# A change to a kernel

A Trainium2 kernel in Tile. Each change is traced through the code before it is run; then its result is given, and at the end why.

## The inputs

The reference program's inputs, by name, type and shape:

~~~text
x: float32 [16, 64, 64, 128]
L0_conv_wf0: float32 [128, 128]
L0_conv_uf0: float32 [128, 128]
L0_conv_bf0: float32 [128]
L0_conv_wf1: float32 [128, 128]
L0_conv_uf1: float32 [128, 128]
L0_conv_bf1: float32 [128]
L0_conv_wi: float32 [128, 128]
L0_conv_ui: float32 [128, 128]
L0_conv_bi: float32 [128]
L0_conv_wo: float32 [128, 128]
L0_conv_uo: float32 [128, 128]
L0_conv_bo: float32 [128]
L0_conv_wc: float32 [128, 128]
L0_conv_uc: float32 [128, 128]
L0_conv_bc: float32 [128]
L1_conv_in_w: float32 [512, 128]
L1_conv_conv_w: float32 [256, 4]
L1_conv_conv_b: float32 [256]
L1_conv_x_w: float32 [40, 256]
L1_conv_dt_w: float32 [256, 8]
L1_conv_dt_b: float32 [256]
L1_conv_A_log: float32 [256, 16]
L1_conv_D: float32 [256]
L1_conv_out_w: float32 [128, 256]
~~~

## The kernel

This version passes the check below.

~~~python
from contextlib import ExitStack
import concourse.bass as bass
import concourse.tile as tile
from concourse import mybir
from concourse._compat import with_exitstack
from concourse.masks import make_identity
F32 = mybir.dt.float32
AF = mybir.ActivationFunctionType
ALU = mybir.AluOpType
PSUM = bass.MemoryType.PSUM
DRAM = bass.MemoryType.DRAM
P = 128
B, HH, WW, C = 16, 64, 64, 128
L = HH * WW
GROUP = 4
GN_EPS = 1e-5
DI, NS, RANK, TAPS = 256, 16, 8, 4
NH = DI // P
NDBL = RANK + 2 * NS
T = 512
NCH = L // T
PAD = TAPS - 1
NB = T // P
HB = B // 2
GI = P // HB
def bc(ap, axis, n):
    ap = ap.unsqueeze(axis)
    shape = list(ap.shape)
    shape[axis] = n
    return ap.to_broadcast(shape)
@with_exitstack
def conv_preact_kernel(ctx: ExitStack, tc: tile.TileContext, a: dict):
    nc = tc.nc
    x, out = a["x"], a["out"]
    const = ctx.enter_context(tc.tile_pool(name="const", bufs=1))
    dram = ctx.enter_context(tc.tile_pool(name="dram", bufs=1, space=DRAM))
    x1 = dram.tile([B * L, C], F32, name="x1")
    ident = const.tile([P, P], F32, name="ident")
    make_identity(nc, ident)
    eps = const.tile([P, 1], F32, name="eps")
    nc.vector.memset(eps, GN_EPS)
    gavg = const.tile([P, P // GROUP, GROUP], F32, name="gavg")
    gsum = const.tile([P, P // GROUP], F32, name="gsum")
    nc.vector.tensor_reduce(
        gsum, ident.rearrange("p (g k) -> p g k", k=GROUP), mybir.AxisListType.X, ALU.add
    )
    nc.vector.tensor_scalar_mul(gavg, bc(gsum, 2, GROUP), 1.0 / GROUP)
    gavg = gavg.rearrange("p g k -> p (g k)")
    def group_norm(pool, psum, mv, n, tag):
        pm = psum.tile([P, n], F32, name=f"pm_{tag}", tag="misc")
        nc.tensor.matmul(pm, lhsT=gavg, rhs=mv[:, :, 0], start=True, stop=True)
        mean = pool.tile([P, n], F32, name=f"mean_{tag}", tag="gn_mean")
        nc.vector.tensor_copy(mean, pm)
        dev = pool.tile([P, n], F32, name=f"dev_{tag}", tag="gn_dev")
        nc.vector.tensor_sub(dev, mv[:, :, 0], mean)
        sq = pool.tile([P, n], F32, name=f"sq_{tag}", tag="gn_sq")
        nc.vector.tensor_mul(sq, dev, dev)
        nc.vector.tensor_add(sq, sq, mv[:, :, 1])
        pv = psum.tile([P, n], F32, name=f"pv_{tag}", tag="misc")
        nc.tensor.matmul(pv, lhsT=gavg, rhs=sq, start=True, stop=True)
        std = pool.tile([P, n], F32, name=f"std_{tag}", tag="gn_std")
        nc.scalar.activation(std, pv, AF.Sqrt, bias=eps)
        scale = pool.tile([P, n], F32, name=f"scale_{tag}", tag="gn_scale")
        nc.vector.reciprocal(scale, std)
        shift = pool.tile([P, n], F32, name=f"shift_{tag}", tag="gn_shift")
        nc.vector.scalar_tensor_tensor(shift, mean, -1.0, scale, ALU.mult, ALU.mult)
        return scale, shift
    layer0(tc, a, const, ident, group_norm, x, x1)
    layer1(tc, a, const, ident, group_norm, x1, out)
def layer0(tc, a, const, ident, group_norm, x, x1):
    nc = tc.nc
    gates = ["f0", "f1", "i", "o", "c"]
    with ExitStack() as ctx:
        wp = ctx.enter_context(tc.tile_pool(name="l0w", bufs=1))
        xp = ctx.enter_context(tc.tile_pool(name="l0x", bufs=8))
        gp = ctx.enter_context(tc.tile_pool(name="l0g", bufs=2))
        psum = ctx.enter_context(tc.tile_pool(name="l0p", bufs=3, space=PSUM))
        SB = 8
        mv = wp.tile([P, B, 2], F32, name="mv")
        for b in range(B):
            stats = gp.tile([P, NCH, 6], F32, name=f"stats_{b}", tag="stats")
            xb = x[b].rearrange("h w c -> (h w) c").rearrange("(p n) c -> p n c", p=P)
            for q in range(L // P // SB):
                xs = xp.tile([P, SB, C], F32, name=f"xs_{b}_{q}", tag="xs", bufs=4)
                nc.sync.dma_start(xs, xb[:, q * SB : (q + 1) * SB, :])
                for g in range(SB // NB):
                    pt = psum.tile([P, T], F32, name=f"ps_{b}_{q}_{g}", tag="misc")
                    for j in range(NB):
                        nc.tensor.transpose(pt[:, j * P : (j + 1) * P], xs[:, g * NB + j, :], ident)
                    nc.vector.bn_stats(stats[:, q * (SB // NB) + g, :], pt)
            nc.vector.bn_aggr(mv[:, b, :], stats.rearrange("p n s -> p (n s)"))
        w_sb = wp.tile([P, 5, C], F32, name="w_sb")
        u_sb = wp.tile([P, 5, C], F32, name="u_sb")
        b_sb = wp.tile([P, 5], F32, name="b_sb")
        for n, g in enumerate(gates):
            nc.scalar.dma_start(w_sb[:, n, :], a[f"L0_conv_w{g}"])
            nc.scalar.dma_start(u_sb[:, n, :], a[f"L0_conv_u{g}"])
            nc.scalar.dma_start(b_sb[:, n : n + 1], a[f"L0_conv_b{g}"].unsqueeze(1))
        scale, shift = group_norm(wp, psum, mv, B, "l0")
        state = {}
        for w in range(2):
            for s in "hc":
                for par in range(2):
                    t = wp.tile([P, HH + 1, HB], F32, name=f"{s}_{w}_{par}")
                    nc.vector.memset(t, 0.0)
                    state[s, w, par] = t
        def rows_of(t, w, k, i, m):
            return bass.AP(
                t.tensor,
                t.offset + w * HB * L * C + i * (WW - 1) * C + k * C,
                [[(WW - 1) * C, m], [L * C, HB], [1, C]],
            )
        def blocks_of(n):
            return [(g, min(GI, n - g * GI)) for g in range(-(-n // GI))]
        def load(k, w):
            lo, hi = max(0, k - (WW - 1)), min(HH - 1, k)
            n = hi - lo + 1
            nm = f"{k}_{w}"
            xl = xp.tile([P, T // P, C], F32, name=f"xl_{nm}", tag="xl")
            for g, m in blocks_of(n):
                nc.sync.dma_start(xl[: m * HB, g, :], rows_of(x, w, k, lo + g * GI, m))
            pt = psum.tile([P, T], F32, name=f"pt_{nm}", tag="misc")
            for g, m in blocks_of(n):
                r = m * HB
                nc.tensor.transpose(pt[:, g * P : g * P + r], xl[:r, g, :], ident[:r, :r])
            xn = gp.tile([P, HH, HB], F32, name=f"xn_{nm}", tag="xn", bufs=3)
            xv = xn[:, :n, :]
            nc.vector.tensor_mul(
                xv,
                pt[:, : n * HB].rearrange("p (i b) -> p i b", b=HB),
                bc(scale[:, w * HB : (w + 1) * HB], 1, n),
            )
            nc.vector.tensor_add(xv, xv, bc(shift[:, w * HB : (w + 1) * HB], 1, n))
            return k, w, lo, n, nm, xl, xv
        def cell(loaded):
            k, w, lo, n, nm, _, xv = loaded
            cols = n * HB
            hp, cp = state["h", w, (k + 1) % 2], state["c", w, (k + 1) % 2]
            hn, cn = state["h", w, k % 2], state["c", w, k % 2]
            up, left = slice(lo, lo + n), slice(lo + 1, lo + 1 + n)
            hs = gp.tile([P, HH, HB], F32, name=f"hs_{nm}", tag="hs")
            nc.vector.tensor_add(hs[:, :n, :], hp[:, up, :], hp[:, left, :])
            rec = [hp[:, up, :], hp[:, left, :]] + [hs[:, :n, :]] * 3
            act = []
            for gi, g in enumerate(gates):
                pg = psum.tile([P, T], F32, name=f"pg_{g}_{nm}", tag="gate", bufs=5)
                pgv = pg[:, :cols]
                nc.tensor.matmul(pgv, lhsT=w_sb[:, gi, :], rhs=xv, start=True, stop=False)
                nc.tensor.matmul(pgv, lhsT=u_sb[:, gi, :], rhs=rec[gi], start=False, stop=True)
                ag = gp.tile([P, HH, HB], F32, name=f"a_{g}_{nm}", tag=f"a_{g}")
                agv = ag[:, :n, :]
                nc.scalar.activation(
                    agv.rearrange("p i b -> p (i b)"),
                    pgv,
                    AF.Tanh if g == "c" else AF.Sigmoid,
                    bias=b_sb[:, gi : gi + 1],
                )
                act.append(agv)
            f0, f1, it, ot, cand = act
            nc.gpsimd.tensor_mul(f0, f0, cp[:, up, :])
            nc.vector.tensor_mul(f1, f1, cp[:, left, :])
            nc.vector.tensor_mul(it, it, cand)
            nc.vector.tensor_add(f0, f0, f1)
            nc.vector.tensor_add(cn[:, left, :], f0, it)
            nc.scalar.activation(cand, cn[:, left, :], AF.Tanh)
            nc.vector.tensor_mul(hn[:, left, :], ot, cand)
        def store(loaded):
            k, w, lo, n, nm, xl, _ = loaded
            hv = state["h", w, k % 2][:, lo + 1 : lo + 1 + n, :].rearrange("p i b -> p (i b)")
            ph = psum.tile([P, T // P, C], F32, name=f"ph_{nm}", tag="misc")
            for g, m in blocks_of(n):
                r = m * HB
                nc.tensor.transpose(ph[:r, g, :], hv[:, g * P : g * P + r], ident)
            full = n // GI
            if full:
                nc.vector.tensor_add(xl[:, :full, :], ph[:, :full, :], xl[:, :full, :])
            if n % GI:
                r = (n % GI) * HB
                nc.vector.tensor_add(xl[:r, full, :], ph[:r, full, :], xl[:r, full, :])
            for g, m in blocks_of(n):
                nc.scalar.dma_start(rows_of(x1, w, k, lo + g * GI, m), xl[: m * HB, g, :])
        steps = [(k, w) for k in range(HH + WW - 1) for w in range(2)]
        before, now = None, load(*steps[0])
        for n in range(len(steps)):
            after = load(*steps[n + 1]) if n + 1 < len(steps) else None
            cell(now)
            if before:
                store(before)
            before, now = now, after
        store(before)
def layer1(tc, a, const, ident, group_norm, x1, out):
    nc = tc.nc
    with ExitStack() as ctx:
        wp = ctx.enter_context(tc.tile_pool(name="l1w", bufs=1))
        xp = ctx.enter_context(tc.tile_pool(name="l1x", bufs=2))
        gp = ctx.enter_context(tc.tile_pool(name="l1g", bufs=2))
        cp = ctx.enter_context(tc.tile_pool(name="l1c", bufs=2))
        vp = ctx.enter_context(tc.tile_pool(name="l1v", bufs=1))
        sp = ctx.enter_context(tc.tile_pool(name="l1s", bufs=2))
        dp = ctx.enter_context(tc.tile_pool(name="l1d", bufs=3, space=DRAM))
        psum = ctx.enter_context(tc.tile_pool(name="l1p", bufs=1, space=PSUM))
        def halves(name, n):
            t = wp.tile([P, NH, n], F32, name=f"{name}_sb")
            src = a[f"L1_conv_{name}"]
            if len(src.shape) == 1:
                src = src.unsqueeze(1)
            nc.scalar.dma_start(t, src.rearrange("(h p) n -> p h n", p=P))
            return t
        in_wT = wp.tile([P, 2 * DI], F32, name="in_wT")
        nc.scalar.dma_start(in_wT, a["L1_conv_in_wT"])
        dt_wT = wp.tile([RANK, DI], F32, name="dt_wT")
        nc.scalar.dma_start(dt_wT, a["L1_conv_dt_wT"])
        x_wT = halves("x_wT", NDBL)
        out_wT = halves("out_wT", C)
        conv_b = halves("conv_b", 1)
        dt_b, dvec = halves("dt_b", 1), halves("D", 1)
        amat = halves("A_log", NS)
        nc.scalar.activation(amat, amat, AF.Exp)
        nc.vector.tensor_scalar_mul(amat, amat, -1.0)
        wk = wp.tile([P, TAPS, DI], F32, name="wk")
        cw = sp.tile([P, NH, T], F32, name="cw", tag="hc", bufs=4)
        cwv = cw.rearrange("p h t -> p (h t)")[:, : DI * TAPS]
        cw_src = a["L1_conv_conv_w"]
        nc.scalar.dma_start(cwv, bass.AP(cw_src.tensor, cw_src.offset, [[0, P], [1, DI * TAPS]]))
        for k in range(TAPS):
            nc.vector.tensor_mul(
                wk[:, k, :], in_wT[:, :DI], cwv.rearrange("p (d k) -> p k d", k=TAPS)[:, k, :]
            )
        xT = []
        for i in range(2):
            t = vp.tile([P, L + 2 * PAD], F32, name=f"xT{i}")
            nc.vector.memset(t[:, :PAD], 0.0)
            nc.vector.memset(t[:, PAD + L :], 0.0)
            xT.append(t)
        yf = vp.tile([P, L // P, DI], F32, name="yf")
        carry = wp.tile([P, 2, NH, NS], F32, name="carry")
        def tokens(t, b, c):
            r = b * L + c * T
            return t[r : r + T, :].rearrange("(j p) c -> p j c", p=P)
        order = [(0, c) for c in range(NCH)] + [(1, c) for c in reversed(range(NCH))]
        NP = len(order)
        BG, CG = 4, 2
        POOL_C = (1, 4, 7, 9, 11, 13)
        def misc(name):
            return psum.tile([P, T], F32, name=name, tag="misc")
        norm = {}
        raw = {}
        def read_load(b, c):
            xl = xp.tile([P, NB, C], F32, name=f"xl_{b}_{c}", tag="xl")
            nc.sync.dma_start(xl, tokens(x1, b, c))
            raw[b, c] = xl
        def read_turn(b, c):
            if b not in norm:
                norm[b] = gp.tile([P, NCH, 6], F32, name=f"st_{b}", tag="stats")
            xl = raw.pop((b, c))
            pt = misc(f"pt_{b}_{c}")
            for j in range(NB):
                nc.tensor.transpose(pt[:, j * P : (j + 1) * P], xl[:, j, :], ident)
            dst = xT[b % 2][:, PAD + c * T : PAD + (c + 1) * T]
            nc.scalar.copy(dst, pt)
            nc.vector.bn_stats(norm[b][:, c, :], dst)
        def normal(b):
            mv = gp.tile([P, 1, 2], F32, name=f"mv_{b}", tag="mv")
            nc.vector.bn_aggr(mv[:, 0, :], norm[b].rearrange("p n s -> p (n s)"))
            norm[b] = group_norm(gp, psum, mv, 1, f"l1_{b}")
        def normalise(b, c):
            scale, shift = norm[b]
            dst = xT[b % 2][:, PAD + c * T : PAD + (c + 1) * T]
            nc.scalar.activation(dst, dst, AF.Identity, bias=shift, scale=scale)
        class Pass:
            def __init__(self, b, n):
                self.b, self.n = b, n
                self.d, self.c = order[n]
                self.second = n >= NCH
                self.first = n % NCH == 0
                self.nm = f"{b}_{n}"
                self.rev = slice(None, None, -1 if self.d else 1)
                self.last = 0 if self.d else T - 1
                self.brow, self.crow, self.da, self.dbx = {}, {}, {}, {}
                self.h, self.hlast, self.hc = {}, {}, {}
                self.summed = 0
                self.py = None
            def conv(self, h):
                if h == 0:
                    self.xc = cp.tile([P, NH, T], F32, name=f"xc_{self.nm}", tag="xc")
                pp = misc(f"pp_{self.nm}_{h}")
                for k in range(TAPS):
                    t0 = self.c * T + (k if self.d == 0 else 2 * PAD - k)
                    nc.tensor.matmul(
                        pp,
                        lhsT=wk[:, k, h * P : (h + 1) * P],
                        rhs=xT[self.b % 2][:, t0 : t0 + T],
                        start=(k == 0),
                        stop=(k == TAPS - 1),
                    )
                nc.scalar.activation(self.xc[:, h, :], pp, AF.Identity, bias=conv_b[:, h, :])
            def gate(self, i):
                if not self.second:
                    return
                if i == 0:
                    self.z = cp.tile([P, NB, DI], F32, name=f"z_{self.nm}", tag="z")
                pp = psum.tile([P, 2, DI], F32, name=f"pz_{self.nm}_{i}", tag="misc")
                for j in range(2):
                    t0 = PAD + self.c * T + (2 * i + j) * P
                    nc.tensor.matmul(
                        pp[:, j, :],
                        lhsT=xT[self.b % 2][:, t0 : t0 + P],
                        rhs=in_wT[:, DI:],
                        start=True,
                        stop=True,
                    )
                nc.scalar.copy(self.z[:, 2 * i : 2 * i + 2, :], pp)
            def silu(self):
                nc.scalar.activation(self.xc, self.xc, AF.Silu)
                if self.second:
                    nc.scalar.activation(self.z, self.z, AF.Silu)
            def xproj(self):
                pd = psum.tile([NDBL, T], F32, name=f"pd_{self.nm}", tag="misc")
                for h in range(NH):
                    nc.tensor.matmul(
                        pd,
                        lhsT=x_wT[:, h, :],
                        rhs=self.xc[:, h, :],
                        start=(h == 0),
                        stop=(h == NH - 1),
                    )
                self.dbl = cp.tile([NDBL, T], F32, name=f"dbl_{self.nm}", tag="dbl")
                nc.scalar.copy(self.dbl, pd)
                self.dram = dp.tile([2 * NS, T], F32, name=f"rows_{self.nm}", tag="rows")
                nc.sync.dma_start(self.dram, self.dbl[RANK:NDBL, :])
            def spread(self, row, n):
                src = bass.AP(
                    self.dram.tensor, self.dram.offset + row * T, [[0, P], [T, n], [1, T]]
                )
                tag, bufs = ("br", 3) if row < NS else ("cr", 4)
                t = sp.tile([P, n, T], F32, name=f"{tag}_{self.nm}_{row}", tag=tag, bufs=bufs)
                for i in range(n):
                    if row < NS:
                        self.brow[row + i] = t[:, i, :]
                    else:
                        self.crow[row - NS + i] = t[:, i, :]
                nc.sync.dma_start(t, src)
            def dtproj(self, h):
                if h == 0:
                    self.dt = cp.tile([P, NH, T], F32, name=f"dt_{self.nm}", tag="dt")
                pv = misc(f"pv_{self.nm}_{h}")
                nc.tensor.matmul(
                    pv,
                    lhsT=dt_wT[:, h * P : (h + 1) * P],
                    rhs=self.dbl[:RANK, :],
                    start=True,
                    stop=True,
                )
                nc.scalar.activation(self.dt[:, h, :], pv, AF.Identity, bias=dt_b[:, h, :])
            def softplus(self):
                nc.scalar.activation(self.dt, self.dt, AF.Softplus)
            def times(self, h):
                if h == 0:
                    self.dtx = cp.tile([P, NH, T], F32, name=f"dtx_{self.nm}", tag="dtx")
                pv = misc(f"pt_{self.nm}_{h}")
                nc.scalar.copy(pv, self.dt[:, h, :])
                nc.vector.tensor_mul(self.dtx[:, h, :], pv, self.xc[:, h, :])
            def decay(self, s):
                for h in range(NH):
                    t = psum.tile([P, T], F32, name=f"da_{self.nm}_{s}_{h}", tag="da", bufs=3)
                    nc.scalar.activation(
                        t, self.dt[:, h, :], AF.Exp, scale=amat[:, h, s : s + 1]
                    )
                    self.da[s, h] = t
            def drive(self, s):
                t = sp.tile([P, NH, T], F32, name=f"dbx_{self.nm}_{s}", tag="dbx", bufs=3)
                nc.gpsimd.tensor_mul(t, self.dtx, bc(self.brow.pop(s), 1, NH))
                self.dbx[s] = t
            def scan(self, s):
                if s in POOL_C:
                    t = sp.tile([P, NH, T], F32, name=f"hst_{self.nm}_{s}", tag="hst", bufs=2)
                else:
                    t = psum.tile([P, NH, T], F32, name=f"hps_{self.nm}_{s}", tag="hps")
                dbx = self.dbx.pop(s)
                for h in range(NH):
                    nc.vector.tensor_tensor_scan(
                        t[:, h, self.rev],
                        self.da.pop((s, h))[:, self.rev],
                        dbx[:, h, self.rev],
                        0.0 if self.first else carry[:, self.d, h, s : s + 1],
                        ALU.mult,
                        ALU.add,
                    )
                self.h[s] = t
                self.hlast[s] = t
            def keep(self, s):
                nc.scalar.copy(
                    carry[:, self.d, :, s : s + 1],
                    self.hlast.pop(s)[:, :, self.last : self.last + 1],
                )
            def out_of(self, s):
                t = sp.tile([P, NH, T], F32, name=f"hc_{self.nm}_{s}", tag="hc", bufs=4)
                eng = nc.gpsimd if s in POOL_C else nc.vector
                eng.tensor_mul(t, self.h.pop(s), bc(self.crow.pop(s), 1, NH))
                self.hc[s] = t
            def skip(self):
                t = sp.tile([P, NH, T], F32, name=f"hc_{self.nm}_x", tag="hc", bufs=4)
                for h in range(NH):
                    nc.scalar.activation(
                        t[:, h, :], self.xc[:, h, :], AF.Copy, scale=dvec[:, h, :]
                    )
                self.hc[NS] = t
            def sums(self, s):
                if self.py is None:
                    self.py = psum.tile([P, NB, DI], F32, name=f"py_{self.nm}", tag="py")
                hc = self.hc.pop(s)
                for j in range(NB):
                    for h in range(NH):
                        nc.tensor.matmul(
                            self.py[:, j, h * P : (h + 1) * P],
                            lhsT=hc[:, h, j * P : (j + 1) * P],
                            rhs=ident,
                            is_transpose=True,
                            start=(self.summed == 0 and j % 2 == 0 and h == 0),
                            stop=(self.summed == NS),
                            skip_group_check=True,
                        )
                self.summed += 1
            def finish(self):
                sl = slice(self.c * NB, (self.c + 1) * NB)
                if not self.second:
                    nc.scalar.copy(yf[:, sl, :], self.py)
                    return
                self.y = cp.tile([P, NB, DI], F32, name=f"y_{self.nm}", tag="y", bufs=1)
                nc.vector.tensor_add(self.py, self.py, yf[:, sl, :])
                nc.vector.tensor_mul(self.y, self.py, self.z)
            def back(self, h):
                if h == 0:
                    self.yt = cp.tile([P, NH, T], F32, name=f"yt_{self.nm}", tag="yt", bufs=1)
                pt = misc(f"pb_{self.nm}_{h}")
                for j in range(NB):
                    nc.tensor.transpose(
                        pt[:, j * P : (j + 1) * P], self.y[:, j, h * P : (h + 1) * P], ident
                    )
                nc.scalar.copy(self.yt[:, h, :], pt)
            def residual(self):
                self.xr = xp.tile([P, NB, C], F32, name=f"xr_{self.nm}", tag="xr")
                nc.sync.dma_start(self.xr, tokens(x1, self.b, self.c))
            def project(self):
                po = misc(f"po_{self.nm}")
                for h in range(NH):
                    nc.tensor.matmul(
                        po,
                        lhsT=out_wT[:, h, :],
                        rhs=self.yt[:, h, :],
                        start=(h == 0),
                        stop=(h == NH - 1),
                    )
                self.o = cp.tile([P, T], F32, name=f"o_{self.nm}", tag="o", bufs=1)
                nc.scalar.copy(self.o, po)
            def store(self):
                po = misc(f"pr_{self.nm}")
                for j in range(NB):
                    nc.tensor.transpose(
                        po[:, j * P : (j + 1) * P], self.o[:, j * P : (j + 1) * P], ident
                    )
                nc.vector.tensor_add(
                    self.xr, self.xr, po.rearrange("p (j c) -> p j c", c=C)
                )
                nc.sync.dma_start(tokens(out, self.b, self.c), self.xr)
        passes = [Pass(b, n) for b in range(B) for n in range(NP)]
        units = [(p, s) for p in range(len(passes)) for s in range(NS)]
        def slot(p, s):
            cur = passes[p] if p >= 0 else None
            nxt = passes[p + 1] if p + 1 < len(passes) else None
            prv = passes[p - 1] if p > 0 else None
            if nxt:
                if s == 2:
                    nxt.conv(0)
                elif s == 4:
                    nxt.conv(1)
                elif s == 5:
                    nxt.gate(0)
                elif s == 6:
                    nxt.gate(1)
                    nxt.silu()
                elif s == 7:
                    nxt.xproj()
                elif s == 8:
                    nxt.dtproj(0)
                elif s == 9:
                    nxt.dtproj(1)
                    nxt.softplus()
                elif s == 11:
                    nxt.times(0)
                elif s == 12:
                    nxt.times(1)
            if prv and prv.second:
                if s == 3:
                    prv.residual()
                    prv.back(0)
                elif s == 7:
                    prv.back(1)
                elif s == 10:
                    prv.project()
                elif s == 13:
                    prv.store()
            if cur:
                b, n = cur.b, cur.n
                if b + 1 < B:
                    if n < NCH:
                        if s == 1:
                            read_load(b + 1, n)
                        if s == 13:
                            read_turn(b + 1, n)
                    else:
                        if n == NCH and s == 1:
                            normal(b + 1)
                        if s == 3:
                            normalise(b + 1, n - NCH)
        B_AT = (-7, -6, 2, 6)
        C_AT = tuple(CG * i - 5 for i in range(NS // CG))
        def spreads(p, s):
            if not 0 <= p < len(passes):
                return
            q = passes[p]
            if s in B_AT:
                q.spread(B_AT.index(s) * BG, BG)
            if s in C_AT:
                q.spread(NS + C_AT.index(s) * CG, CG)
        with tc.manual_schedule():
            for c in range(NCH):
                read_load(0, c)
                read_turn(0, c)
            normal(0)
            for c in range(NCH):
                normalise(0, c)
            for s in range(NS):
                slot(-1, s)
                spreads(0, s - NS)
            first = passes[0]
            first.drive(0)
            first.drive(1)
            first.decay(0)
            def at(u):
                return (passes[units[u][0]], units[u][1]) if 0 <= u < len(units) else (None, 0)
            waiting = []
            def sum_due(u):
                while waiting and waiting[0][0] <= u:
                    _, qy, sy = waiting.pop(0)
                    qy.sums(sy)
                    if qy.summed == NS + 1:
                        qy.finish()
            for u in range(len(units) + 1):
                q, s = at(u)
                q1, s1 = at(u - 1)
                if q1:
                    q1.keep(s1)
                qn, sn = at(u + 1)
                if qn:
                    qn.decay(sn)
                if q:
                    q.scan(s)
                    if s not in POOL_C:
                        q.out_of(s)
                if q1 and s1 in POOL_C:
                    q1.out_of(s1)
                qd, sd = at(u + 2)
                if qd:
                    qd.drive(sd)
                if q:
                    due = u + (3 if s in POOL_C or s == 0 else 2)
                    waiting.append((max([due] + [w[0] for w in waiting]), q, s))
                    if s == 9:
                        q.skip()
                        waiting.append((waiting[-1][0], q, NS))
                sum_due(u)
                if q:
                    p = units[u][0]
                    slot(p, s)
                    spreads(p, s)
                    spreads(p + 1, s - NS)
            sum_due(len(units) + 9)
            end = passes[-1]
            end.residual()
            end.back(0)
            end.back(1)
            end.project()
            end.store()
_TRANSPOSED = ["in_w", "x_w", "dt_w", "out_w"]
_SHAPE = (B, HH, WW, C)
def kernel(**inputs):
    import numpy as _np
    import concourse.bacc as _bacc
    from concourse.bass_utils import run_bass_kernel_spmd as _run
    nc = _bacc.Bacc("TRN2", target_bir_lowering=False, num_devices=1)
    arrays, args = {}, {}
    for name, v in inputs.items():
        v = _np.asarray(v)
        if name.removeprefix("L1_conv_") in _TRANSPOSED:
            name, v = name + "T", v.T
        v = _np.ascontiguousarray(v)
        arrays[f"in_{name}_dram"] = v
        args[name] = nc.dram_tensor(
            f"in_{name}_dram", v.shape, mybir.dt.from_np(v.dtype), kind="ExternalInput"
        ).ap()
    got = nc.dram_tensor("out_0_dram", (B * L, C), F32, kind="ExternalOutput").ap()
    args["out"] = got
    with tile.TileContext(nc) as tc:
        conv_preact_kernel(tc, args)
    r = _run(nc, [arrays], core_ids=[0])
    return r.results[0]["out_0_dram"].reshape(_SHAPE)
~~~

## The check

Each version is built for the chip and then run in the instruction-level simulator with its race detector on. The run must end, and the outputs must be finite and agree with the reference within bounds. A version can fail by a data race, a semaphore race, a deadlock, NaN or inf, wrong values, a read of memory that it has not written, or a refusal by the build. The simulator fills memory that was never written with NaN and refuses most reads of bytes that still belong to an earlier tile. Tile gives a tile its slot at its first write; tiles of one tag take their slots in the order in which the code first writes them, while other ready work may be reordered; a deadlock over slots is found when the kernel is built.

## Change 1, to the kernel above

~~~diff
--- before.py
+++ after.py
@@ -232,6 +232,9 @@
             nc.vector.memset(t[:, :PAD], 0.0)
             nc.vector.memset(t[:, PAD + L :], 0.0)
             xT.append(t)
+        ddiag = wp.tile([P, NH, P], F32, name="ddiag")
+        for h in range(NH):
+            nc.vector.tensor_scalar_mul(ddiag[:, h, :], ident, dvec[:, h, :])
         yf = vp.tile([P, L // P, DI], F32, name="yf")
         carry = wp.tile([P, 2, NH, NS], F32, name="carry")
         def tokens(t, b, c):
@@ -239,14 +242,14 @@
             return t[r : r + T, :].rearrange("(j p) c -> p j c", p=P)
         order = [(0, c) for c in range(NCH)] + [(1, c) for c in reversed(range(NCH))]
         NP = len(order)
-        BG, CG = 4, 2
-        POOL_C = (1, 4, 7, 9, 11, 13)
+        TURNED = (1, 4, 7, 9, 12, 15)
+        PLAIN = tuple(s for s in range(NS) if s not in TURNED)
         def misc(name):
             return psum.tile([P, T], F32, name=name, tag="misc")
         norm = {}
         raw = {}
         def read_load(b, c):
-            xl = xp.tile([P, NB, C], F32, name=f"xl_{b}_{c}", tag="xl")
+            xl = xp.tile([P, NB, C], F32, name=f"xl_{b}_{c}", tag="xl", bufs=1)
             nc.sync.dma_start(xl, tokens(x1, b, c))
             raw[b, c] = xl
         def read_turn(b, c):
@@ -328,17 +331,19 @@
                 nc.scalar.copy(self.dbl, pd)
                 self.dram = dp.tile([2 * NS, T], F32, name=f"rows_{self.nm}", tag="rows")
                 nc.sync.dma_start(self.dram, self.dbl[RANK:NDBL, :])
-            def spread(self, row, n):
-                src = bass.AP(
-                    self.dram.tensor, self.dram.offset + row * T, [[0, P], [T, n], [1, T]]
-                )
-                tag, bufs = ("br", 3) if row < NS else ("cr", 4)
-                t = sp.tile([P, n, T], F32, name=f"{tag}_{self.nm}_{row}", tag=tag, bufs=bufs)
-                for i in range(n):
-                    if row < NS:
-                        self.brow[row + i] = t[:, i, :]
-                    else:
-                        self.crow[row - NS + i] = t[:, i, :]
+            def bturn(self):
+                pt = psum.tile([P, NB, NDBL], F32, name=f"pbt_{self.nm}", tag="misc")
+                for j in range(NB):
+                    nc.tensor.transpose(
+                        pt[:, j, :], self.dbl[:, j * P : (j + 1) * P], ident[:NDBL, :NDBL]
+                    )
+                self.bt = cp.tile([P, NB, NS], F32, name=f"bt_{self.nm}", tag="bt")
+                nc.scalar.copy(self.bt, pt[:, :, RANK : RANK + NS])
+            def spread(self, kind, s):
+                row = s if kind == "b" else NS + s
+                src = bass.AP(self.dram.tensor, self.dram.offset + row * T, [[0, P], [1, T]])
+                t = sp.tile([P, T], F32, name=f"{kind}r_{self.nm}_{s}", tag=f"{kind}r", bufs=6)
+                (self.brow if kind == "b" else self.crow)[s] = t
                 nc.sync.dma_start(t, src)
             def dtproj(self, h):
                 if h == 0:
@@ -360,23 +365,54 @@
                 pv = misc(f"pt_{self.nm}_{h}")
                 nc.scalar.copy(pv, self.dt[:, h, :])
                 nc.vector.tensor_mul(self.dtx[:, h, :], pv, self.xc[:, h, :])
-            def decay(self, s):
-                for h in range(NH):
+            def turn(self, i):
+                if i == 0:
+                    self.dtxt = cp.tile([P, NB, DI], F32, name=f"dtxt_{self.nm}", tag="dtxt")
+                pt = psum.tile([P, 2, DI], F32, name=f"ptx_{self.nm}_{i}", tag="misc")
+                for j in range(2):
+                    for h in range(NH):
+                        nc.tensor.transpose(
+                            pt[:, j, h * P : (h + 1) * P],
+                            self.dtx[:, h, (2 * i + j) * P : (2 * i + j + 1) * P],
+                            ident,
+                        )
+                nc.scalar.copy(self.dtxt[:, 2 * i : 2 * i + 2, :], pt)
+            def decay(self, s, h):
+                if s in TURNED:
+                    if h == 0:
+                        self.das = sp.tile([P, NH, T], F32, name=f"das_{self.nm}_{s}", tag="das")
+                    t = self.das[:, h, :]
+                else:
                     t = psum.tile([P, T], F32, name=f"da_{self.nm}_{s}_{h}", tag="da", bufs=3)
-                    nc.scalar.activation(
-                        t, self.dt[:, h, :], AF.Exp, scale=amat[:, h, s : s + 1]
-                    )
-                    self.da[s, h] = t
+                nc.scalar.activation(t, self.dt[:, h, :], AF.Exp, scale=amat[:, h, s : s + 1])
+                self.da[s, h] = t
             def drive(self, s):
                 t = sp.tile([P, NH, T], F32, name=f"dbx_{self.nm}_{s}", tag="dbx", bufs=3)
                 nc.gpsimd.tensor_mul(t, self.dtx, bc(self.brow.pop(s), 1, NH))
                 self.dbx[s] = t
+            def drive_turned(self, s):
+                t = sp.tile([P, NB, DI], F32, name=f"dbt_{self.nm}_{s}", tag="dbt")
+                for j in range(NB):
+                    nc.scalar.activation(
+                        t[:, j, :], self.dtxt[:, j, :], AF.Copy, scale=self.bt[:, j, s : s + 1]
+                    )
+                self.dbt = t
+            def drive_back(self, s):
+                t = psum.tile([P, NH, T], F32, name=f"hps_{self.nm}_{s}", tag="hps")
+                for h in range(NH):
+                    for j in range(NB):
+                        nc.tensor.transpose(
+                            t[:, h, j * P : (j + 1) * P],
+                            self.dbt[:, j, h * P : (h + 1) * P],
+                            ident,
+                        )
+                self.dbx[s] = t
             def scan(self, s):
-                if s in POOL_C:
+                dbx = self.dbx.pop(s)
+                if s in TURNED:
+                    t = dbx
+                else:
                     t = sp.tile([P, NH, T], F32, name=f"hst_{self.nm}_{s}", tag="hst", bufs=2)
-                else:
-                    t = psum.tile([P, NH, T], F32, name=f"hps_{self.nm}_{s}", tag="hps")
-                dbx = self.dbx.pop(s)
                 for h in range(NH):
                     nc.vector.tensor_tensor_scan(
                         t[:, h, self.rev],
@@ -395,18 +431,12 @@
                 )
             def out_of(self, s):
                 t = sp.tile([P, NH, T], F32, name=f"hc_{self.nm}_{s}", tag="hc", bufs=4)
-                eng = nc.gpsimd if s in POOL_C else nc.vector
+                eng = nc.vector if s in TURNED else nc.gpsimd
                 eng.tensor_mul(t, self.h.pop(s), bc(self.crow.pop(s), 1, NH))
                 self.hc[s] = t
-            def skip(self):
-                t = sp.tile([P, NH, T], F32, name=f"hc_{self.nm}_x", tag="hc", bufs=4)
-                for h in range(NH):
-                    nc.scalar.activation(
-                        t[:, h, :], self.xc[:, h, :], AF.Copy, scale=dvec[:, h, :]
-                    )
-                self.hc[NS] = t
             def sums(self, s):
-                if self.py is None:
+                new = self.py is None
+                if new:
                     self.py = psum.tile([P, NB, DI], F32, name=f"py_{self.nm}", tag="py")
                 hc = self.hc.pop(s)
                 for j in range(NB):
@@ -416,11 +446,23 @@
                             lhsT=hc[:, h, j * P : (j + 1) * P],
                             rhs=ident,
                             is_transpose=True,
-                            start=(self.summed == 0 and j % 2 == 0 and h == 0),
+                            start=(new and j % 2 == 0 and h == 0),
                             stop=(self.summed == NS),
                             skip_group_check=True,
                         )
                 self.summed += 1
+            def skip(self, j):
+                for h in range(NH):
+                    nc.tensor.matmul(
+                        self.py[:, j, h * P : (h + 1) * P],
+                        lhsT=self.xc[:, h, j * P : (j + 1) * P],
+                        rhs=ddiag[:, h, :],
+                        start=False,
+                        stop=False,
+                        skip_group_check=True,
+                    )
+                if j == NB - 1:
+                    self.summed += 1
             def finish(self):
                 sl = slice(self.c * NB, (self.c + 1) * NB)
                 if not self.second:
@@ -439,7 +481,7 @@
                     )
                 nc.scalar.copy(self.yt[:, h, :], pt)
             def residual(self):
-                self.xr = xp.tile([P, NB, C], F32, name=f"xr_{self.nm}", tag="xr")
+                self.xr = xp.tile([P, NB, C], F32, name=f"xr_{self.nm}", tag="xr", bufs=1)
                 nc.sync.dma_start(self.xr, tokens(x1, self.b, self.c))
             def project(self):
                 po = misc(f"po_{self.nm}")
@@ -465,6 +507,7 @@
                 nc.sync.dma_start(tokens(out, self.b, self.c), self.xr)
         passes = [Pass(b, n) for b in range(B) for n in range(NP)]
         units = [(p, s) for p in range(len(passes)) for s in range(NS)]
+        SKIP_AT = (5, 6, 9, 10)
         def slot(p, s):
             cur = passes[p] if p >= 0 else None
             nxt = passes[p + 1] if p + 1 < len(passes) else None
@@ -482,6 +525,7 @@
                 elif s == 7:
                     nxt.xproj()
                 elif s == 8:
+                    nxt.bturn()
                     nxt.dtproj(0)
                 elif s == 9:
                     nxt.dtproj(1)
@@ -490,11 +534,15 @@
                     nxt.times(0)
                 elif s == 12:
                     nxt.times(1)
+                elif s == 13:
+                    nxt.turn(0)
+                elif s == 14:
+                    nxt.turn(1)
             if prv and prv.second:
                 if s == 3:
                     prv.residual()
                     prv.back(0)
-                elif s == 7:
+                elif s == 4:
                     prv.back(1)
                 elif s == 10:
                     prv.project()
@@ -502,27 +550,32 @@
                     prv.store()
             if cur:
                 b, n = cur.b, cur.n
+                if s in SKIP_AT:
+                    cur.skip(SKIP_AT.index(s))
                 if b + 1 < B:
                     if n < NCH:
-                        if s == 1:
+                        if s == 6:
                             read_load(b + 1, n)
-                        if s == 13:
+                        if s == 15:
                             read_turn(b + 1, n)
                     else:
                         if n == NCH and s == 1:
                             normal(b + 1)
                         if s == 3:
                             normalise(b + 1, n - NCH)
-        B_AT = (-7, -6, 2, 6)
-        C_AT = tuple(CG * i - 5 for i in range(NS // CG))
         def spreads(p, s):
             if not 0 <= p < len(passes):
                 return
             q = passes[p]
             if s in B_AT:
-                q.spread(B_AT.index(s) * BG, BG)
+                for r in B_AT[s]:
+                    q.spread("b", r)
             if s in C_AT:
-                q.spread(NS + C_AT.index(s) * CG, CG)
+                q.spread("c", C_AT[s])
+        B_AT = {}
+        for i, r in enumerate(PLAIN):
+            B_AT.setdefault(-7 + i // 2 if i < 6 else PLAIN[i - 6] - 1, []).append(r)
+        C_AT = {r - 4: r for r in range(NS)}
         with tc.manual_schedule():
             for c in range(NCH):
                 read_load(0, c)
@@ -533,48 +586,76 @@
             for s in range(NS):
                 slot(-1, s)
                 spreads(0, s - NS)
-            first = passes[0]
-            first.drive(0)
-            first.drive(1)
-            first.decay(0)
             def at(u):
                 return (passes[units[u][0]], units[u][1]) if 0 <= u < len(units) else (None, 0)
+            plain = [u for u in range(len(units)) if units[u][1] in PLAIN]
+            place = {u: i for i, u in enumerate(plain)}
             waiting = []
+            ahead = {"unit": 0, "h": 0, "psum": 0, "sbuf": 0}
             def sum_due(u):
                 while waiting and waiting[0][0] <= u:
                     _, qy, sy = waiting.pop(0)
                     qy.sums(sy)
                     if qy.summed == NS + 1:
                         qy.finish()
+            def decays(u):
+                while ahead["unit"] < min(len(units), u + 4):
+                    qd, sd = at(ahead["unit"])
+                    if sd in TURNED:
+                        if ahead["h"] == 0:
+                            if ahead["sbuf"] == 2:
+                                return
+                            ahead["sbuf"] += 1
+                    else:
+                        if ahead["psum"] == 3:
+                            return
+                        ahead["psum"] += 1
+                    qd.decay(sd, ahead["h"])
+                    ahead["h"] += 1
+                    if ahead["h"] == NH:
+                        ahead["h"] = 0
+                        ahead["unit"] += 1
+            for i in range(2):
+                qd, sd = at(plain[i])
+                qd.drive(sd)
+            passes[0].drive_turned(TURNED[0])
+            decays(-1)
             for u in range(len(units) + 1):
                 q, s = at(u)
                 q1, s1 = at(u - 1)
                 if q1:
                     q1.keep(s1)
-                qn, sn = at(u + 1)
-                if qn:
-                    qn.decay(sn)
                 if q:
                     q.scan(s)
-                    if s not in POOL_C:
+                    if s in TURNED:
                         q.out_of(s)
-                if q1 and s1 in POOL_C:
+                if q1 and s1 in PLAIN:
                     q1.out_of(s1)
-                qd, sd = at(u + 2)
-                if qd:
-                    qd.drive(sd)
+                    i = place[u - 1] + 2
+                    if i < len(plain):
+                        qd, sd = at(plain[i])
+                        qd.drive(sd)
+                qb, sb = at(u + 1)
+                if qb and sb in TURNED:
+                    qb.drive_back(sb)
+                decays(u)
+                qt, st = at(u + 2)
+                if qt and st in TURNED and u + 2 > TURNED[0]:
+                    qt.drive_turned(st)
                 if q:
-                    due = u + (3 if s in POOL_C or s == 0 else 2)
+                    due = u + (2 if s in TURNED else 3)
                     waiting.append((max([due] + [w[0] for w in waiting]), q, s))
-                    if s == 9:
-                        q.skip()
-                        waiting.append((waiting[-1][0], q, NS))
+                    if s in TURNED:
+                        ahead["sbuf"] -= 1
+                    else:
+                        ahead["psum"] -= 2
                 sum_due(u)
                 if q:
                     p = units[u][0]
                     slot(p, s)
                     spreads(p, s)
                     spreads(p + 1, s - NS)
+                decays(u)
             sum_due(len(units) + 9)
             end = passes[-1]
             end.residual()
~~~

### Trace

1. Hunks in order.
   - New `ddiag` in `wp` ([128, 2, 128] F32), built from `ident` and `dvec`.
   - `POOL_C` becomes `TURNED` = (1, 4, 7, 9, 12, 15), and `PLAIN` is the other ten rows.
   - `xl` and `xr` in `xp` go to `bufs=1`.
   - New `bturn` (`bt` in `cp`, PSUM tag `misc`). `spread` loads one row, with `br` and `cr` at 6 slots.
   - New `turn` (`dtxt` in `cp`). `decay` takes `h`, with `das` in `sp` for turned rows.
   - New `drive_turned` (`dbt` in `sp`) and `drive_back` (PSUM `hps`). `scan` runs in place for turned rows and into `hst` for plain ones.
   - `out_of` swaps engines. `skip` becomes matmuls into `py`, and `start` uses `new`.
   - `slot` timings, `B_AT`, `C_AT` and the main loop with its `ahead` counters are rewritten.

2. `ddiag`. `tensor_scalar_mul(ddiag[:, h, :], ident, dvec[:, h, :])` takes a [128, 1] SBUF scalar that `halves("D", 1)` loaded under that name. In `skip`, lhsT = xc[d, token] and rhs = diag(D), so the output is [token, d] = xc·D, which is the old skip term. It closes.

3. `py` flags. `py` is 4 KiB, so j = 0, 1 lie in one bank and j = 2, 3 in the next. `start=(new and j % 2 == 0 and h == 0)` clears each bank once, at the first `sums`. Row 0 is due at u + 3, so `py` exists from s = 3, and `SKIP_AT` begins at s = 5. Could `skip` overwrite? The Trainium skill's PSUM page says a matmul without the first flag adds where the bit is set. `sums(0)` set those columns. `summed` reaches 16 + 1 = 17 at row 15, so `finish` fires and `stop` falls on the last transpose.

4. Operands by memory. A plain scan reads `da` (PSUM) and `dbx` (SBUF) and writes `hst` (SBUF). A turned scan reads `das` (SBUF) and `hps` (PSUM) and writes `hps` with the same pattern. Each has one PSUM input. GpSimd `out_of` runs for plain rows only, on `hst` and `cr`, so it touches no PSUM. `bc(self.crow.pop(s), 1, NH)` now gets a whole tile, as `bc(gsum, 2, GROUP)` does. These close.

5. PSUM space. `misc` takes 1 bank, `da` 3, `hps` 2 and `py` 2, which is 8. `pbt` is 4·40·4 = 640 bytes and `ptx` is 2 KiB, so both fit one `misc` bank.

6. `hps` has one slot. Is row 9 written too early? `drive_back(9)` runs at u = 8, after `out_of(7)` at u = 7 and `keep(7)` at the head of u = 8. The 15 → 1 gap across passes is also 2. `dbt`: `drive_turned(9)` is at u = 7, after `drive_back(7)` at u = 6. `dtxt` is complete at s = 14 and first used at s = 15. All close.

7. `decays`. The first call has the limit 3: unit 0 takes two `da`, unit 1 one `das`, unit 2 one half, and then `psum` is 3. After `scan(0)` the count drops by 2. Unit u + 1 is always the oldest undecayed or already done, so both its halves exist by the end of iteration u. On a blocked return the head is a later unit, or the call after the decrement finishes it.

8. `hc`, 4 slots. Writes run 1, 0, 2, 4, 3, 5, 7, 6, 9, 8 and so on. At u = 9, rows 7, 6, 9, 8 are live, which is 4, and sums 6 and 7 follow. At u = 17, rows 15, 14 and the next pass's 1, 0 are live, which is 4. `hst` peaks at 2 and `dbx` stays within 3.

9. `cr`, 6 slots: row r is loaded at the end of r − 4 and freed at r or r + 1, so at most 5 are live.
   `br`, 6 slots: `B_AT` is −7:[0, 2], −6:[3, 5], −5:[6, 8], −1:[10], 1:[11], 2:[13], 4:[14]. `drive` of plain index j is at plain[j−2] + 1, so row 13 goes at 11 and row 14 at 12. At the end of iteration 11 the live rows are 14, 0, 2, 3, 5, then 6 makes six. Row 8 is a seventh and waits for `drive(14)` at u = 12.
   Is that a cycle? `drive(14)` follows `out_of(11)` on GpSimd, which needs `cr` 11, loaded at s = 7. Its own row 14 was loaded at s = 4. Nothing there needs the later sync-queue DMAs, so the wait is a stall if the scheduler lets other engines proceed.

10. `xl` with one slot: `read_load` at s = 6 and `read_turn` at s = 15 fall in the same pass. In the preamble each load is followed by its turn. `xr`: `residual` at s = 3 and `store` at s = 13, so one slot is enough.

11. SBUF in bytes per partition during `layer1`, with small tiles padded to 32.
   - const: 512 + 32 + 512 + 128 = 1,184.
   - `wp`: 2,048 + 1,024 + 320 + 1,024 + 96 + 128 + 4,096 + 256 + 1,024 (`ddiag`) = 10,016.
   - `vp`: 32,832 + 32,768 = 65,600.
   - `xp`: 2,048 + 2,048 = 4,096.
   - `gp`: 384 + 64 + 384 = 832.
   - `cp`: 2·(5·4,096 + 2,048 + 256) = 45,568 for `xc`, `z`, `dt`, `dtx`, `dtxt`, `dbl`, `bt`, plus 10,240 for `y`, `yt`, `o`, which is 55,808.
   - `sp`: `br` 12,288 + `cr` 12,288 + `das` 8,192 + `dbx` 12,288 + `dbt` 8,192 + `hst` 8,192 + `hc` 16,384 = 77,824.
   - Sum: 215,360.

12. The Trainium skill's SBUF page gives 224 KiB active less 16 KiB of descriptor scratch, about 208 KiB = 212,992 bytes. The new sum is 2,368 bytes over. Does the same count fit the passing version? There `wp` is 8,992, `xp` 8,192, `cp` 47,104 and `sp` 24,576 + 16,384 + 12,288 + 8,192 + 16,384 = 77,824. The total is 209,728, which is 3,264 under the limit. The change adds 1,024 + 512 + 8,192 and saves 4,096, a net 5,632, more than that slack. `layer0`'s pools are closed by its `ExitStack`, so they neither help nor add. The padding of small tiles is a few hundred bytes and cannot account for 2,368.

13. Weighing. Data flow, PSUM flags, operand memories and the counters close. The `br` stall in step 9 is possible trouble only under a strict scheduler. The SBUF total is met first, at allocation and on every schedule. The doubt is whether the limit is exactly 208 KiB, as the page marks it approximate. The forecast is a refusal by the build for lack of SBUF space, when `layer1`'s pools are placed.

Verdict before the run: the build refuses it (chance of passing: 27 in 100).

### Result

The version was refused by the build.

~~~text
ValueError: Not enough space for pool "l1s" with 76 kb per partition, max_allocated=0 in MemoryType.SB. There was 73.53125 kb per partition left
  Pool allocated at kernel.py:199
  line 686, in kernel: conv_preact_kernel(tc, args)
~~~

## Trying a fix

Steps 11 and 12 found this fault. Pool `l1s` asks for 76 kb, step 11's 77,824 bytes; 73.53125 kb is 75,296, so 2,528 are missing. Dropping one slot each from `br` and `cr` frees 4,096 inside that pool; the `br` loads must then follow the drives.

~~~diff
--- before.py
+++ after.py
@@ -343,5 +343,5 @@
                 row = s if kind == "b" else NS + s
                 src = bass.AP(self.dram.tensor, self.dram.offset + row * T, [[0, P], [1, T]])
-                t = sp.tile([P, T], F32, name=f"{kind}r_{self.nm}_{s}", tag=f"{kind}r", bufs=6)
+                t = sp.tile([P, T], F32, name=f"{kind}r_{self.nm}_{s}", tag=f"{kind}r", bufs=5)
                 (self.brow if kind == "b" else self.crow)[s] = t
                 nc.sync.dma_start(t, src)
@@ -573,7 +573,5 @@
             if s in C_AT:
                 q.spread("c", C_AT[s])
-        B_AT = {}
-        for i, r in enumerate(PLAIN):
-            B_AT.setdefault(-7 + i // 2 if i < 6 else PLAIN[i - 6] - 1, []).append(r)
+        B_AT = {-7: [0, 2], -6: [3], -5: [5], -4: [6], 0: [8, 10], 1: [11], 3: [13], 4: [14]}
         C_AT = {r - 4: r for r in range(NS)}
         with tc.manual_schedule():
~~~

`l1s` falls to 73,728 bytes, 1,568 under what was left. `cr` peaks at five live rows. With the new `B_AT`, five `br` rows are loaded before the first `drive`, and every later load follows the drive that frees its slot, so the wait of step 9 goes too. PSUM stays at eight banks. What remains is whatever the refusal hid: the in-place scan on `hps`, or the plain matmuls of `skip` adding onto transposes in `py`. Chance of passing: 82 in 100.

The patched version passed the check.

The run confirms that 4,096 bytes are enough and that the data flow, flags and counters of the change pass; it was in the simulator, not on a chip. The patch cures the fault for the check. It gives up some prefetch: `br` rows 5, 6, 8, 10 and 13 load later. The try's "the `br` loads must then follow the drives" is unproven: no run has the slot cut without the new `B_AT`.

## Why change 1 failed

The rule that decides is capacity per partition: SBUF pools open at the same time share about 208 KiB by the Trainium skill's SBUF page, and the message sets the exact ceiling. The pool it names is only the last to be placed. `l1s` totals the same in the passing kernel, which was protected by lacking `dtxt`, `bt` and `ddiag`: the pools ahead of `l1s` took 131,904 bytes there and take 137,536 after change 1.

On a chip. The build refuses this version, so no program exists and nothing reaches a chip.

The trace in hindsight. Steps 11 and 12 decided it, and step 11's sums recount exactly. Step 12's "The new sum is 2,368 bytes over" holds only against 212,992 bytes: the message gives 2,528. Its "3,264 under the limit" is likewise 3,104 by the message's ceiling of 212,832 bytes, 160 below the approximate 212,992; the trace named that approximation as its doubt, and the result settles it. The 160 bytes are not itemised by printed lines.

Step 9's possible `br` stall is real as a count, and it has a second place: before the main loop, rows 0, 2, 3, 5, 6, 8 and 10 are seven loads for six slots, ahead of the first `drive`. Whether step 9's would block was not run. The patched version lacks both: rows 8 and 10 move to s = 0, and every load after the first five comes after the drive that frees its slot.

To carry over. When a change adds tiles to a kernel near SBUF capacity, add every pool per partition in bytes, including pools ahead of the last one, and compare with about 208 KiB; the pool named by the refusal need not be the one that grew.
